# A change to a kernel

A Trainium2 kernel in raw Bass. Each change is traced through the code before it is run; then its result is given, and at the end why.

## The inputs

From the reference program:

~~~python
kernel_name = 'mk_perceiver_d2_seqx_r8_e801e3'
~~~

The reference program's inputs, by name, type and shape:

~~~text
x: float32 [1, 64, 128]
ctx_1024: float32 [1, 6272, 128]
L0_xattn_W: float32 [128, 128]
L0_xattn_b: float32 [128]
L0_attn_Wq: float32 [128, 128]
L0_attn_Wk: float32 [128, 128]
L0_attn_Wv: float32 [128, 128]
L0_attn_Wo: float32 [128, 128]
L0_attn_Wg1: float32 [128, 8]
L0_attn_Wg2: float32 [8, 128]
L0_attn_ln_w: float32 [128]
L0_attn_ln_b: float32 [128]
L0_ffn_attn_mask: bool [512, 512]
L0_ffn_Wg: float32 [128, 16]
L0_ffn_Wq: float32 [16, 128, 64]
L0_ffn_bq: float32 [16, 64]
L0_ffn_Wkv: float32 [16, 128, 128]
L0_ffn_bkv: float32 [16, 128]
L0_ffn_Wo: float32 [16, 64, 128]
L0_ffn_bo: float32 [128]
L0_ffn_ln_g: float32 [128]
L0_ffn_ln_b: float32 [128]
L1_xattn_qkv_w: float32 [384, 128]
L1_xattn_qkv_b: float32 [384]
L1_xattn_sa_out_w: float32 [128, 128]
L1_xattn_sa_out_b: float32 [128]
L1_xattn_in_proj_w: float32 [384, 128]
L1_xattn_in_proj_b: float32 [384]
L1_xattn_mha_out_w: float32 [128, 128]
L1_xattn_mha_out_b: float32 [128]
L1_xattn_lin1_w: float32 [512, 128]
L1_xattn_lin1_b: float32 [512]
L1_xattn_lin2_w: float32 [128, 512]
L1_xattn_lin2_b: float32 [128]
L1_xattn_ln1_g: float32 [128]
L1_xattn_ln1_b: float32 [128]
L1_xattn_ln2_g: float32 [128]
L1_xattn_ln2_b: float32 [128]
L1_xattn_ln3_g: float32 [128]
L1_xattn_ln3_b: float32 [128]
L1_attn_rms_w: float32 [128]
L1_attn_in_W: float32 [128, 512]
L1_attn_in_b: float32 [512]
L1_attn_conv_w: float32 [256, 4]
L1_attn_conv_b: float32 [256]
L1_attn_A_log: float32 [256, 16]
L1_attn_dbc_W: float32 [256, 48]
L1_attn_dbc_b: float32 [48]
L1_attn_dup_W: float32 [16, 256]
L1_attn_dup_b: float32 [256]
L1_attn_out_W: float32 [256, 128]
L1_attn_out_b: float32 [128]
L1_ffn_W_exp: float32 [128, 512]
L1_ffn_b_exp: float32 [512]
L1_ffn_up_weights: float32 [9, 256, 2, 2]
L1_ffn_up_bias: float32 [512]
L1_ffn_down_weights: float32 [9, 256, 2, 2]
L1_ffn_W_con: float32 [512, 128]
L1_ffn_b_con: float32 [128]
L1_ffn_down_bias: float32 [128]
~~~

## The kernel

This version passes the check below. Parts that the changes do not touch are left out, as marked.

~~~python
from contextlib import ExitStack
import numpy as np
import concourse.bass as bass
from concourse import mybir
T = 64
D = 128
M = 6272
TILES = M // D
CHUNK = 4
CHUNKS = -(-TILES // CHUNK)
HALF0 = 25
HALF1 = TILES - HALF0
H0, HD0 = 16, 8
H1, HD1 = 8, 16
PAIRS = H1 // 2
HV = HD1 + 1
CONSTANTS = 7
STEPS1 = PAIRS * CHUNKS
POOL_FROM = 44
LAG = CHUNKS + 3
N = 16
DI = 256
FF = 512
FB = FF // D
STAGES = 9
LO = 5
RING = 4
EPS = 1e-5
RMS_EPS = 1e-6
NORMS = ["x", "x1", "gated", "ffn", "tgt", "t1", "t2", "t3", "rms", "x4", "x5"]
FIRST = [("W0", D), ("ident", D), ("b0", 1), ("swap", D), ("pair_sum", D), ("stack", T), ("W0T", D)]
KV = [("WvT", D)]
MATS = [("Wq", D), ("Wk", D), ("Wv", D), ("Wg1", HD0), ("Wo", D), ("rotT", D), ("cosT", T), ("sinT", T),
# ... lines 34 to 36 left out
LATE = [("lin1T", FF), ("lin1_b", FB), ("lin2T", FB * D), ("rms_w", 1), ("in_W", 2 * DI), ("in_b", 4),
        ("conv_w", 8), ("conv_b", 2), ("A_log", 2 * N), ("dbc_W", 2 * 48), ("dup_b", 2), ("out_W", 2 * D),
        ("up_bias", FB)]
BFLY = [("exp", FF), ("conT", FF)]
PACKS = {"first": FIRST, "kv": KV, "mats": MATS, "late": LATE, "bfly": BFLY}
ROWS = ["b0", "sa_out_b", "mha_out_b", "lin2_b", "out_b", "b_con", "down_bias"]
WIDE = ["ffn_g", "ffn_b", "ln1_g", "ln1_b", "ln2_g", "ln2_b", "ln3_g", "ln3_b"]
SMALL = [("Wg2", D), ("dup_W", 2 * D), ("dt_b", 1), ("bc_b", 1), ("own", N), ("onesB", D), ("onesC", D),
         ("b_exp", 32), ("coef_lo", LO * 2 * 32), ("coef_hi", (STAGES - LO) * 2 * 16)]
def offsets(entries):
    at, out = 0, {}
    for name, width in entries:
        out[name] = (at, at + width)
        at += width
    return out, at
def build(nc, x_in, ctxT_in, ctxN_in, first_in, kv_in, mats_in, late_in, bfly_in, rows_in, wide_in, small_in, coef_in, out):
    f32 = mybir.dt.float32
    ACT = mybir.ActivationFunctionType
    ALU = mybir.AluOpType
    X = mybir.AxisListType.X
    ctx = ExitStack()
    with ctx:
        sems = {}
        def sem(name):
            if name not in sems:
                sems[name] = ctx.enter_context(nc.semaphore(name))
            return sems[name]
        def sb(name, *shape):
            return ctx.enter_context(nc.sbuf_tensor(name, list(shape), f32))
# ... lines 66 to 71 left out
        def of(p, name, lo=0, hi=None):
            a, b = place[p][name]
            return pack[p][:, a + lo:(a + hi if hi is not None else b)]
        def sm(name, rows):
            a, b = small_at[name]
            return small[0:rows, a:b]
        rows = sb("rows", 1, len(ROWS) * D)
        def row(name):
            i = ROWS.index(name)
            return rows[0:1, i * D:(i + 1) * D]
        wide = sb("wide", T, len(WIDE) * D)
        def wd(name):
            i = WIDE.index(name)
            return wide[:, i * D:(i + 1) * D]
        ident = of("first", "ident")
        ctxT = sb("ctxT", D, M)
        V = sb("V", D, TILES * H1 * HV + 16)
        v_parts = V[:, 0:TILES * H1 * HV].rearrange("p (t h d) -> p t h d", h=H1, d=HV)
        scoresA = sb("scoresA", D, M)
        big = sb("big", D, M)
        ctxN = big[:, :].rearrange("p (t c) -> p t c", c=D)
        scores = [scoresA, big]
        pT = sb("pT", D, 3, CHUNK * D)
        coefs = sb("coefs", D, RING, 2, FF)
# ... lines 96 to 98 left out
        LN = len(NORMS)
# ... lines 100 to 102 left out
        def nm(name):
            i = NORMS.index(name)
            return norm[:, i * D:(i + 1) * D]
        def nth(name):
            return sum(n not in ("ffn", "t3") for n in NORMS[:NORMS.index(name) + 1])
        x1, x2, x3, x4, x5, x6 = (sb(f"x{i}", T, D) for i in range(1, 7))
        used = [0]
        def after(_name, parts, *shape):
            n = int(np.prod(shape))
            flat = V[0:parts, used[0]:used[0] + n]
            used[0] += n
            assert used[0] <= M
            if len(shape) == 1:
                return flat
            names = "abc"[:len(shape)]
            return flat.rearrange(f"p ({' '.join(names)}) -> p {' '.join(names)}", **dict(zip(names, shape)))
        xnT = sb("xnT", D, 2, T)
        qWT, cp = sb("qWT", D, T), sb("cp", D, 1)
        cmax, lsum = sb("cmax", D, 8), sb("lsum", D, 8)
        nmax0, nmaxM, w0, l0, wl, rL, fac = (sb(n, D, 1) for n in ("nmax0", "nmaxM", "w0", "l0", "wl", "rL", "fac"))
        o_sc, attT = sb("o_sc", D, D), sb("attT", D, T)
        xn1T = sb("xn1T", D, 2, T)
        tanh_qk, s2, s2cos, s2sin, qk = (sb(n, D, 2, T) for n in ("tanh_qk", "s2", "s2cos", "s2sin", "qk"))
        q_heads = big[:, 0:H0 * T].rearrange("p (h n) -> p h n", h=H0)
        energy = big[:, 2048:2048 + H0 // 2 * T].rearrange("p (h n) -> p h n", h=H0 // 2)
        g1T, tanh_gate = sb("g1T", HD0, T), sb("tanh_gate", T, D)
        v_halves = sb("v_halves", D, 2, T)
        gated, yT = sb("gated", T, D), sb("yT", D, T)
        x2b, tgtT, vT, t1, z6T = sb("x2b", T, D), sb("tgtT", D, T), sb("vT", D, T), sb("t1", T, D), sb("z6T", D, T)
        xg, x_q, q_all = sb("xg", T, D), sb("x_q", T, D), sb("q_all", D, T)
        q_wide = sb("q_wide", D, H1, T)
        qk1 = sb("qk1", D, H1, T)
        cp1 = sb("cp1", D, PAIRS)
        run_max = sb("run_max", D, 2, CHUNK, D)
        tile_max = sb("tile_max", D, D)
        max1, minus1, rl1 = (sb(n, D, PAIRS) for n in ("max1", "minus1", "rl1"))
        shift_cols, shift = sb("shift_cols", D, D), sb("shift", D, 2, D)
        oS, ca, caT = sb("oS", D, 2, D), sb("ca", T, D), sb("caT", D, T)
        t2, z7T, x7g, x7, hT, t3, x3b = after("t2", T, D), after("z7T", D, T), after("x7g", T, D), after("x7", T, D), after("hT", D, FB, T), after("t3", T, D), sb("x3b", T, D)
        hmT = after("hmT", D, T)
        pad = sb("pad", D, 2, T + 3)
        xc, tanh_xc, xs2 = after("xc", D, 2, T), after("tanh_xc", D, 2, T), after("xs2", D, 2, T)
        gT, tanh_g, gs2 = after("gT", D, 2, T), after("tanh_g", D, 2, T), after("gs2", D, 2, T)
        dtT, bcT = after("dtT", N, T), after("bcT", 2 * N, T)
        bc_own = big[0:2 * N, 0:N * T].rearrange("p (n t) -> p n t", n=N)
        z, zneg, ez, lz, zpos, delta, dx = (after(n, D, 2, T) for n in ("z", "zneg", "ez", "lz", "zpos", "delta", "dx"))
        expA = sb("expA", D, 2, N)
        dA, Bx, hs = (ctxT[:, i * 2 * N * T:(i + 1) * 2 * N * T].rearrange("p (b n t) -> p b n t", b=2, n=N) for i in range(3))
        decay = scoresA[:, 0:2 * N * T].rearrange("p (b n t) -> p b n t", b=2, n=N)
        hC = scoresA[:, 2 * N * T:4 * N * T].rearrange("p (b n t) -> p b n t", b=2, n=N)
        c_rows = big[:, N * T:2 * N * T].rearrange("p (n t) -> p n t", n=N)
        y, yg, xr = after("y", D, 2, T), after("yg", D, 2, T), after("xr", T, D)
        x6T, h6T, gl6 = after("x6T", D, T), after("h6T", D, FB, T), after("gl6", D, FB, T)
        hidden = {"up": [of("bfly", "exp"), sb("upB", D, FF)[:]], "dn": [of("bfly", "conT"), sb("dnB", D, FF)[:]]}
        partner = sb("partner", D, FF)
        wup, wdn = hidden["up"][STAGES % 2], after("wdn", D, FB, D)
        b_lo, b_hi = [sm("b_exp", 16), sb("b_lo", 16, 32)[:]], [sb("b_hiA", 32, 16)[:], sb("b_hiB", 32, 16)[:]]
        b_partner = sb("b_partner", 32, 32)
        beff = after("beff", D, FB)
        PS = ctx.enter_context(nc.psum_tensor("PS", [D, 8, 512], f32))
        S_BANKS, T_BANKS, O_BANKS, F_BANKS = (0, 1, 6, 2), (2, 3), (4, 7), (5, 6)
        def width(c):
            return min(CHUNK, TILES - CHUNK * c) * D
        STEPS = [("up", k) for k in range(STAGES)] + [("dn", k) for k in reversed(range(STAGES))]
        def by_pool(n):
            return n >= POOL_FROM and n % 4 == 3
        def shifts(n):
            pool_ = sum(by_pool(i) for i in range(n + 1))
            return n + 1 - pool_, pool_
        def by_tile(ap):
            return ap.rearrange("p (t q) -> p t q", q=D)
        def shift_of(n):
            g, c = divmod(n, CHUNKS)
            return shift[:, g % 2:g % 2 + 1, :].to_broadcast([D, width(c) // D, D])
        def chunk1(n):
            g, c = divmod(n, CHUNKS)
            return scores[g % 2][:, 512 * c:512 * c + width(c)]
        def ctxT_pieces(j):
            a = HALF0 * D
            return (1024 * j, min(1024 * j + 1024, a)), (a + 1024 * j, min(a + 1024 * j + 1024, M))
        def ctxN_pieces(j):
            return (8 * j, min(8 * j + 8, HALF0)), (HALF0 + 8 * j, min(HALF0 + 8 * j + 8, TILES))
        block = ctx.enter_context(nc.Block())
        @block.sync
        def _(sp):
            sp.dma_start(x[:], x_in).then_inc(sem("x_in"), 16)
            sp.dma_start(pack["first"][:], first_in).then_inc(sem("first_in"), 16)
            for j in range(4):
# ... lines 191 to 203 left out
            sp.dma_start(wide[:], wide_in).then_inc(sem("wide_in"), 16)
            sp.dma_start(pack["late"][:], late_in).then_inc(sem("late_in"), 16)
            for i in range(2 * STAGES):
                if i >= RING:
                    sp.wait_ge(sem("coefs_used"), i - RING + 1)
                sp.dma_start(coefs[:, i % RING, :, :].rearrange("p j f -> p (j f)"), coef_in[i:i + 1, :].to_broadcast([D, 2 * FF])).then_inc(sem(f"coefs_in{i % RING}"), 16)
            sp.wait_ge(sem("x6"), 1)
            sp.dma_start(out, x6[:]).then_inc(sem("stored"), 16)
            sp.wait_ge(sem("stored"), 16)
        @block.gpsimd
        def _(pool):
            def rsqrt(name):
                i = NORMS.index(name)
                pool.wait_ge(sem("var_ready"), i + 1)
                pool.tensor_tensor(rstd[:, i:i + 1], var_eps[:, i:i + 1], half_power[:], ALU.pow).then_inc(sem("rstd_ready"), 1)
            steps = [0]
            def link(ins):
                steps[0] += 1
                ins.then_inc(sem("pool_step"), 1)
                pool.wait_ge(sem("pool_step"), steps[0])
            def butterfly(dst, src, t, coef, stride):
                def half(ap, h):
                    return ap.rearrange("p (n h s) -> p n h s", h=2, s=stride)[:, :, h, :]
                for h in range(2):
                    link(pool.tensor_tensor(half(t, h), half(src, 1 - h), half(coef[:, 1, :], h), ALU.mult))
                link(pool.tensor_tensor(dst, src, coef[:, 0, :], ALU.mult))
                link(pool.tensor_tensor(dst, dst, t, ALU.add))
            stages = iter(enumerate(STEPS))
            def stage(n=1):
                for _ in range(n):
                    i, (which, k) = next(stages)
                    bufs, m = hidden[which], i % STAGES
                    pool.wait_ge(sem(f"coefs_in{i % RING}"), 16 * (i // RING + 1))
                    butterfly(bufs[(m + 1) % 2], bufs[m % 2], partner[:], coefs[:, i % RING], 1 << k)
                    pool.sem_inc(sem("coefs_used"), 1)
# ... lines 239 to 255 left out
            rsqrt("tgt")
            rsqrt("t1")
            pool.wait_ge(sem("normed"), nth("t1"))
            link(pool.tensor_tensor(xg[:], nm("t1"), wd("ln1_g"), ALU.mult))
            pool.tensor_tensor(x_q[:], xg[:], wd("ln1_b"), ALU.add).then_inc(sem("x_q"), 1)
            pool.tensor_tensor(x3b[:], x3[:], wd("ln3_b"), ALU.add).then_inc(sem("x3b"), 1)
            stage(2)
            pool.wait_ge(sem("b_hi"), 1)
            hi = sm("coef_hi", 32).rearrange("p (k j f) -> p k j f", k=STAGES - LO, j=2)
            for k in range(STAGES - LO):
                butterfly(b_hi[(k + 1) % 2], b_hi[k % 2], b_partner[:, 0:16], hi[:, k], 1 << k)
            pool.sem_inc(sem("b_up"), 1)
            stage(STAGES - 3)
            pool.sem_inc(sem("up_done"), 1)
            stage(STAGES - 3)
            for m in range(STEPS1):
                if by_pool(m):
                    pool.wait_ge(sem("shift"), m // CHUNKS + 1)
                    pool.wait_ge(sem("s1_out"), m + 1)
                    pool.wait_ge(sem("run_max"), m + 1)
                    t = by_tile(chunk1(m))
                    pool.tensor_tensor(t, t, shift_of(m), ALU.add).then_inc(sem("shifted_pool"), 1)
            stage(1)
            rsqrt("t2")
            pool.wait_ge(sem("normed"), nth("t2"))
            link(pool.tensor_tensor(x7g[:], nm("t2"), wd("ln2_g"), ALU.mult))
            pool.tensor_tensor(x7[:], x7g[:], wd("ln2_b"), ALU.add).then_inc(sem("x7"), 1)
            rsqrt("t3")
            rsqrt("rms")
            rsqrt("x4")
            pool.wait_ge(sem("normed"), nth("x4"))
            pool.tensor_tensor(xr[:], nm("x4"), x4[:], ALU.add).then_inc(sem("xr"), 1)
            stage(2)
            pool.sem_inc(sem("dn_done"), 1)
            pool.wait_ge(sem("delta"), 1)
            pool.wait_ge(sem("expA"), 1)
            pool.tensor_tensor(dA[:, 1], delta[:, 1:2, :].to_broadcast([D, N, T]), expA[:, 1, :].unsqueeze(2).to_broadcast([D, N, T]), ALU.mult).then_inc(sem("dA1"), 1)
            pool.wait_ge(sem("scanned"), 1)
            for h in range(2):
                n = slice(h * N // 2, (h + 1) * N // 2)
                pool.wait_ge(sem("c_rows"), h + 1)
                pool.tensor_tensor(hC[:, 0, n], c_rows[:, n], hs[:, 0, n], ALU.mult).then_inc(sem("hC0"), 1)
            rsqrt("x5")
        @block.scalar
        def _(act):
            A = act.activation
            fills = iter(range(CHUNKS))
            def fill(n=1):
                for _ in range(n):
                    c = next(fills)
                    act.wait_ge(sem("fill"), c + 1)
                    A(v_parts[:, c * CHUNK:c * CHUNK + width(c) // D, :, 0:HD1], PS[:, F_BANKS[c % 2], 0:width(c)].rearrange("p (t h d) -> p t h d", h=H1, d=HD1),
                      ACT.Copy).then_inc(sem("fill_out"), 1)
            act.wait_ge(sem("nmax0"), 1)
            for j in range(7):
                P, w = (D, 512) if j < 6 else (T, D)
                s = scoresA[0:P, 512 * j:512 * j + w]
                A(s, s, ACT.Exp, bias=nmax0[0:P], accum_out=lsum[0:P, j:j + 1]).then_inc(sem("exp0"), 1)
            act.wait_ge(sem("nmaxM"), 1)
            A(w0[:], nmax0[:], ACT.Exp, scale=-1.0, bias=nmaxM[:]).then_inc(sem("w0"), 1)
            fill(2)
            act.wait_ge(sem("qkT"), 1)
            A(tanh_qk[:], PS[:, 0, 0:2 * T].rearrange("p (a n) -> p a n", a=2), ACT.Tanh, scale=0.5).then_inc(sem("tanh_qk"), 1)
            act.wait_ge(sem("g1"), 1)
            A(g1T[:], PS[0:HD0, 1, 0:T], ACT.Copy).then_inc(sem("g1T"), 1)
            act.wait_ge(sem("v0"), 1)
            act.wait_ge(sem("constants"), CONSTANTS)
            for h in range(2):
                P = slice(T * h, T * h + T)
                A(v_halves[P, h, :], PS[P, 2, T * h:T * h + T], ACT.Copy).then_inc(sem("v_halves"), 1)
            act.wait_ge(sem("gate"), 1)
            A(tanh_gate[:], PS[0:T, 7, 256:256 + D], ACT.Tanh, scale=0.5).then_inc(sem("tanh_gate"), 1)
            fill(8)
            act.wait_ge(sem("v1"), 1)
            A(vT[:], PS[:, 1, 0:T], ACT.Identity, bias=of("mats", "sa_bv")).then_inc(sem("vT"), 1)
            fill(3)
            act.wait_ge(sem("late_in"), 16)
            A(expA[:].rearrange("p b n -> p (b n)"), of("late", "A_log"), ACT.Exp).then_inc(sem("expA"), 1)
            act.wait_ge(sem("b_turned"), 1)
            A(b_hi[0], PS[0:32, 7, 384:400], ACT.Copy).then_inc(sem("b_hi"), 1)
            for n in range(STEPS1 + LAG + 1):
                if n < STEPS1:
                    act.wait_ge(sem("s1"), n + 1)
                    if n >= 2 * CHUNKS:
                        act.wait_ge(sem("pv"), n - 2 * CHUNKS + 1)
                    A(chunk1(n), PS[:, S_BANKS[n % 4], 0:width(n % CHUNKS)], ACT.Copy).then_inc(sem("s1_out"), 1)
                if n > LAG:
                    m = n - LAG - 1
                    by_dve, pooled = shifts(m)
                    if by_pool(m):
                        act.wait_ge(sem("shifted_pool"), pooled)
                    else:
                        act.wait_ge(sem("shifted"), by_dve)
                    A(chunk1(m), chunk1(m), ACT.Exp).then_inc(sem("exp1"), 1)
            act.wait_ge(sem("lin1_b"), 1)
            for b in (2, 3):
                A(hT[:, b, :], PS[:, 1, T * (b - 2):T * (b - 1)], ACT.Relu, bias=of("late", "lin1_b", b, b + 1)).then_inc(sem("h_act"), 1)
            act.wait_ge(sem("gate1"), 1)
            for b in range(2):
                A(gT[:, b, :], PS[:, 1, T * b:T * b + T], ACT.Identity, bias=of("late", "in_b", 2 + b, 3 + b)).then_inc(sem("gT"), 1)
            act.wait_ge(sem("gT"), 2)
            A(tanh_g[:], gT[:], ACT.Tanh, scale=0.5).then_inc(sem("tanh_g"), 1)
            act.wait_ge(sem("xc"), 1)
            A(tanh_xc[:], xc[:], ACT.Tanh, scale=0.5).then_inc(sem("tanh_xc"), 1)
            act.wait_ge(sem("dt_low"), 1)
            A(dtT[:], PS[0:N, 2, 0:T], ACT.Identity, scale=0.5, bias=sm("dt_b", N)).then_inc(sem("dtT"), 1)
            act.preload_act_table_set("natural_log_exp_and_others")
            act.wait_ge(sem("zneg"), 1)
            A(ez[:], zneg[:], ACT.Exp).then_inc(sem("ez"), 1)
            act.wait_ge(sem("ez"), 1)
            A(lz[:], ez[:], ACT.Ln, bias=1.0).then_inc(sem("lz"), 1)
            for b in range(2):
                act.wait_ge(sem(f"dA{b}"), 1)
                A(decay[:, b, :, 1:T], dA[:, b, :, 1:T], ACT.Exp, scale=-1.0).then_inc(sem("decay"), 1)
            for h in range(2):
                act.wait_ge(sem("c_wide"), h + 1)
                A(c_rows[:, h * N // 2:(h + 1) * N // 2, :], PS[:, 2 + h, :].rearrange("p (n t) -> p n t", t=T), ACT.Copy).then_inc(sem("c_rows"), 1)
            act.wait_ge(sem("dn_turned"), 1)
            A(wdn[:, :, :], PS[:, 7, :].rearrange("p (b c) -> p b c", b=FB), ACT.Copy).then_inc(sem("wdn"), 1)
            act.preload_act_table(ACT.Gelu)
            act.wait_ge(sem("beff"), 1)
            act.wait_ge(sem("h6"), 1)
            for b in range(FB):
                A(gl6[:, b, :], PS[:, 0, T * b:T * b + T], ACT.Gelu, bias=beff[:, b:b + 1]).then_inc(sem("gelu"), 1)
        @block.vector
        def _(dve):
            steps = [0]
            def link(ins):
                steps[0] += 1
                ins.then_inc(sem("dve_step"), 1)
                dve.wait_ge(sem("dve_step"), steps[0])
            def variance(name, src, scale=1.0, eps=EPS):
                i = NORMS.index(name)
                link(dve.bn_stats(stats[:, 6 * i:6 * i + 6], src))
                link(dve.bn_aggr(mv[:, 2 * i:2 * i + 2], stats[:, 6 * i:6 * i + 6]))
                dve.tensor_scalar(var_eps[:, i:i + 1], mv[:, 2 * i + 1:2 * i + 2], scale, eps, ALU.mult, ALU.add).then_inc(sem("var_ready"), 1)
            def normalise(name, src, mean_of=None):
                i, m = NORMS.index(name), NORMS.index(mean_of or name)
                dve.wait_ge(sem("rstd_ready"), i + 1)
                dve.tensor_scalar(nm(name), src, mv[:, 2 * m:2 * m + 1], rstd[:, i:i + 1], ALU.subtract, ALU.mult).then_inc(sem("normed"), 1)
            def layer_norm(name, src):
                variance(name, src)
                normalise(name, src)
            def norm_onto(name, dst, src, gain, base):
                i = NORMS.index(name)
                link(dve.scalar_tensor_tensor(nm(name), src, mv[:, 2 * i:2 * i + 1], gain, ALU.subtract, ALU.mult))
                dve.wait_ge(sem("rstd_ready"), i + 1)
                link(dve.scalar_tensor_tensor(dst, nm(name), rstd[:, i:i + 1], base, ALU.mult, ALU.add))
            dve.memset(v_parts[:, :, :, HD1:HV], 1.0).then_inc(sem("constants"), 1)
# ... lines 405 to 412 left out
            dve.wait_ge(sem("norm_turned"), 1)
            dve.tensor_copy(xnT[:], PS[:, 7, 0:T].unsqueeze(1).to_broadcast([D, 2, T])).then_inc(sem("norm_columns"), 1)
            dve.wait_ge(sem("qW"), 1)
            dve.tensor_copy(qWT[:], PS[:, 7, 64:64 + T]).then_inc(sem("qWT"), 1)
            link(dve.tensor_copy(cp[:], PS[:, 7, 128:129]))
            for j in range(7):
                P, w = (D, 512) if j < 6 else (T, D)
                dve.wait_ge(sem("s0"), j + 1)
                dve.tensor_scalar(scoresA[0:P, 512 * j:512 * j + w], PS[0:P, S_BANKS[j % 2], 0:w], cp[0:P], None,
# ... lines 422 to 427 left out
            for c in range(7):
                w = 512 if c < 6 else D
                dve.wait_ge(sem("turned0"), c + 1)
                if c >= 3:
# ... lines 432 to 448 left out
            dve.wait_ge(sem("norm_turned"), 2)
            dve.tensor_copy(xn1T[:], PS[:, 4, 0:T].unsqueeze(1).to_broadcast([D, 2, T])).then_inc(sem("norm_columns"), 1)
            dve.wait_ge(sem("tanh_qk"), 1)
            dve.scalar_tensor_tensor(s2[:], tanh_qk[:], 1.0, PS[:, 0, 0:2 * T].rearrange("p (a n) -> p a n", a=2), ALU.add, ALU.mult).then_inc(sem("s2"), 1)
            dve.wait_ge(sem("s2"), 1)
            link(dve.tensor_tensor(s2cos[:], s2[:], of("mats", "cosT").unsqueeze(1).to_broadcast([D, 2, T]), ALU.mult))
            dve.wait_ge(sem("rotated"), 1)
            link(dve.tensor_tensor(s2sin[:], PS[:, 3, 0:2 * T].rearrange("p (a n) -> p a n", a=2), of("mats", "sinT").unsqueeze(1).to_broadcast([D, 2, T]), ALU.mult))
            link(dve.tensor_tensor(qk[:], s2cos[:], s2sin[:], ALU.add))
            for h in range(2):
                dve.tensor_tensor(q_heads[:, 8 * h:8 * h + 8, :], qk[:, 0:1, :].to_broadcast([D, 8, T]),
                                  of("mats", "head", 8 * h, 8 * h + 8).unsqueeze(2).to_broadcast([D, 8, T]), ALU.mult).then_inc(sem("q_heads"), 1)
            dve.wait_ge(sem("energy"), 1)
            dve.tensor_tensor(energy[:, :, :], PS[:, 0, :].rearrange("p (h n) -> p h n", h=8),
                              of("mats", "causal").unsqueeze(1).to_broadcast([D, 8, T]), ALU.mult).then_inc(sem("masked"), 1)
            dve.wait_ge(sem("tanh_gate"), 1)
            dve.wait_ge(sem("lin_att"), 1)
# ... lines 466 to 487 left out
            link(dve.tensor_scalar(q_all[:], PS[:, 4, 256:256 + T], of("mats", "bq"), None, ALU.add))
            dve.tensor_tensor(q_wide[:, 2:H1, :], q_all[:].unsqueeze(1).to_broadcast([D, H1 - 2, T]),
                              of("mats", "head1", 2, H1).unsqueeze(2).to_broadcast([D, H1 - 2, T]), ALU.mult).then_inc(sem("q_wide"), 1)
            def queries(h):
                dve.wait_ge(sem("qk1"), h + 1)
                cols = slice(0, 2) if h == 0 else slice(2, H1)
                dve.tensor_copy(qk1[:, cols, :], PS[:, 2 + h, 0:(2 if h == 0 else 6) * T].rearrange("p (h n) -> p h n", n=T)).then_inc(sem("qk1_out"), 1)
                dve.tensor_copy(cp1[:, 0:1] if h == 0 else cp1[:, 1:PAIRS], PS[:, 2 + h, 480:481] if h == 0 else PS[:, 2 + h, 481:484]).then_inc(sem("cp1"), 1)
            queries(0)
            dve.wait_ge(sem("cp1"), 1)
            for n in range(STEPS1 + LAG + 6):
# ... lines 499 to 504 left out
                if 1 <= n <= STEPS1:
# ... lines 506 to 508 left out
                    if c == 0:
                        dve.tensor_copy(m, s).then_inc(sem("run_max"), 1)
                    else:
                        dve.wait_ge(sem("run_max"), n - 1)
                        dve.tensor_tensor(m, m, s, ALU.max).then_inc(sem("run_max"), 1)
# ... lines 514 to 519 left out
                if c == 0 and 1 <= g <= PAIRS:
                    dve.wait_ge(sem("max_turned"), g)
                    link(dve.tensor_reduce(max1[:, g - 1:g], PS[:, 3, 0:D], X, ALU.max))
                    link(dve.tensor_scalar(minus1[:, g - 1:g], max1[:, g - 1:g], cp1[:, g - 1:g], -1.0, ALU.add, ALU.mult))
                    dve.tensor_scalar(shift_cols[:], minus1[:, g - 1:g].to_broadcast([D, D]), cp1[:, g - 1:g], None, ALU.add).then_inc(sem("shift_cols"), 1)
                if c == 1 and 1 <= g <= PAIRS:
                    dve.wait_ge(sem("shift_rows"), g)
                    dve.tensor_copy(shift[:, (g - 1) % 2, :], PS[:, 3, D:2 * D]).then_inc(sem("shift"), 1)
                done, late = divmod(n - LAG - CHUNKS - 2, CHUNKS)
                if 0 <= done < PAIRS and late == 1:
                    dve.wait_ge(sem("pv"), (done + 1) * CHUNKS)
                    dve.tensor_copy(oS[:, done % 2, :], PS[:, O_BANKS[done % 2], 0:D]).then_inc(sem("oS"), 1)
                if 0 <= done < PAIRS and late == 3:
                    dve.wait_ge(sem("heads"), done + 1)
                    link(dve.reciprocal(rl1[:, done:done + 1], PS[:, 5, HD1:HV]))
                    for p in range(2):
                        P = slice(T * p, T * p + T)
# ... lines 537 to 545 left out
            dve.wait_ge(sem("b_columns"), 1)
            dve.tensor_tensor(beff[:], PS[:, 6, 0:FB], of("late", "up_bias"), ALU.add).then_inc(sem("beff"), 1)
            dve.wait_ge(sem("norm_turned"), 6)
            dve.tensor_scalar(z7T[:], PS[:, 2, 0:T], of("mats", "ln2_g"), of("mats", "ln2_b"), ALU.mult, ALU.add).then_inc(sem("norm_columns"), 1)
            dve.wait_ge(sem("lin1_a"), 1)
            for b in (0, 1):
                dve.tensor_scalar(hT[:, b, :], PS[:, 0, T * b:T * b + T], of("late", "lin1_b", b, b + 1), 0.0, ALU.add, ALU.max).then_inc(sem("h_dve"), 1)
            dve.wait_ge(sem("ff"), 1)
            dve.wait_ge(sem("x7"), 1)
# ... lines 555 to 563 left out
            dve.wait_ge(sem("rmsT"), 1)
            dve.tensor_scalar(hmT[:], PS[:, 2, 256:256 + T], of("late", "rms_w"), None, ALU.mult).then_inc(sem("hmT"), 1)
            dve.wait_ge(sem("x_in1"), 1)
            dve.wait_ge(sem("constants"), CONSTANTS)
            for b in range(2):
                dve.tensor_scalar(pad[:, b, 3:3 + T], PS[:, 0, T * b:T * b + T], of("late", "in_b", b, b + 1), None, ALU.add).then_inc(sem("pad"), 1)
            dve.wait_ge(sem("pad"), 2)
            for k in range(4):
                for b in range(2):
                    w = of("late", "conv_w", 4 * b + k, 4 * b + k + 1)
                    if k == 0:
                        ins = dve.tensor_scalar(xc[:, b, :], pad[:, b, 0:T], w, of("late", "conv_b", b, b + 1), ALU.mult, ALU.add)
                    else:
                        ins = dve.scalar_tensor_tensor(xc[:, b, :], pad[:, b, k:k + T], w, xc[:, b, :], ALU.mult, ALU.add)
                    ins.then_inc(sem("taps"), 1)
                dve.wait_ge(sem("taps"), 2 * k + 2)
            dve.sem_inc(sem("xc"), 1)
            dve.wait_ge(sem("tanh_g"), 1)
            dve.scalar_tensor_tensor(gs2[:], tanh_g[:], 1.0, gT[:], ALU.add, ALU.mult).then_inc(sem("gs2"), 1)
            dve.wait_ge(sem("tanh_xc"), 1)
            dve.scalar_tensor_tensor(xs2[:], tanh_xc[:], 1.0, xc[:], ALU.add, ALU.mult).then_inc(sem("xs2"), 1)
            dve.memset(decay[:, :, :, 0:1], 0.0).then_inc(sem("decay_zero"), 1)
            dve.wait_ge(sem("bc"), 1)
            link(dve.tensor_scalar(bcT[:], PS[0:2 * N, 3, 0:T], 0.5, sm("bc_b", 2 * N), ALU.mult, ALU.add))
            def bc_half(h):
                n = slice(h * N // 2, (h + 1) * N // 2)
                dve.tensor_tensor(bc_own[:, n, :], bcT[:].unsqueeze(1).to_broadcast([2 * N, N // 2, T]),
                                  sm("own", 2 * N)[:, n].unsqueeze(2).to_broadcast([2 * N, N // 2, T]), ALU.mult).then_inc(sem("bc_own"), 1)
            bc_half(0)
            dve.wait_ge(sem("dt"), 1)
            for b in range(2):
                dve.tensor_scalar(z[:, b, :], PS[:, 4, T * b:T * b + T], of("late", "dup_b", b, b + 1), None, ALU.add).then_inc(sem("z"), 1)
            dve.wait_ge(sem("z"), 2)
            dve.scalar_tensor_tensor(zneg[:], z[:], -1.0, z[:], ALU.mult, ALU.min).then_inc(sem("zneg"), 1)
            bc_half(1)
            link(dve.tensor_scalar(zpos[:], z[:], 0.0, None, ALU.max))
            dve.wait_ge(sem("xs2"), 1)
            dve.wait_ge(sem("lz"), 1)
            dve.tensor_tensor(delta[:], zpos[:], lz[:], ALU.add).then_inc(sem("delta"), 1)
            dve.wait_ge(sem("delta"), 1)
            dve.wait_ge(sem("expA"), 1)
            dve.tensor_tensor(dA[:, 0], delta[:, 0:1, :].to_broadcast([D, N, T]), expA[:, 0, :].unsqueeze(2).to_broadcast([D, N, T]), ALU.mult).then_inc(sem("dA0"), 1)
            link(dve.scalar_tensor_tensor(dx[:], delta[:], 0.5, xs2[:], ALU.mult, ALU.mult))
            dve.wait_ge(sem("b_wide"), 2)
            dve.wait_ge(sem("decay_zero"), 1)
            for b in range(2):
                link(dve.tensor_tensor(Bx[:, b], PS[:, 0:2, :].rearrange("p k (n t) -> p (k n) t", t=T), dx[:, b:b + 1, :].to_broadcast([D, N, T]), ALU.mult))
                dve.wait_ge(sem("decay"), b + 1)
                flat = [a[:, b].rearrange("p n t -> p (n t)") for a in (hs, decay, Bx)]
                dve.tensor_tensor_scan(flat[0], flat[1], flat[2], 0.0, ALU.mult, ALU.add).then_inc(sem("scanned"), 1)
            dve.wait_ge(sem("gs2"), 1)
            for b in range(2):
                if b == 0:
                    dve.wait_ge(sem("hC0"), 2)
                else:
                    dve.wait_ge(sem("scanned"), 2)
                    dve.wait_ge(sem("c_rows"), 2)
                    link(dve.tensor_tensor(hC[:, b], c_rows, hs[:, b], ALU.mult))
                link(dve.reduce_sum(y[:, b, :], hC[:, b].rearrange("p n t -> p t n"), X))
                dve.scalar_tensor_tensor(yg[:, b, :], y[:, b, :], 0.5, gs2[:, b, :], ALU.mult, ALU.mult).then_inc(sem("yg"), 1)
            dve.wait_ge(sem("ssm"), 1)
            dve.wait_ge(sem("xr"), 1)
            link(dve.tensor_tensor(x5[:], PS[0:T, 4, 256:256 + D], xr[:], ALU.add))
            layer_norm("x5", x5[:])
            dve.wait_ge(sem("norm_turned"), 7)
            dve.tensor_copy(x6T[:], PS[:, 1, 0:T]).then_inc(sem("norm_columns"), 1)
            dve.wait_ge(sem("ff6"), 1)
            dve.tensor_tensor(x6[:], PS[0:T, 2, 128:128 + D], x5[:], ALU.add).then_inc(sem("x6"), 1)
        @block.tensor
        def _(pe):
            mm = pe.matmul
            def turn(out_, in_):
                return pe.transpose(out_, in_, ident[0:T, 0:T])
            fills = iter(range(CHUNKS))
            def fill(n=1):
                for _ in range(n):
                    c = next(fills)
                    if c >= 2:
                        pe.wait_ge(sem("fill_out"), c - 1)
                    if c == 0:
                        pe.wait_ge(sem("kv_in"), 16)
                        for j in range(4):
                            pe.wait_ge(sem(f"ctxT_in{j}"), 32 if j < 3 else 16)
                    for t in range(width(c) // D):
                        tile = CHUNK * c + t
                        ins = mm(PS[:, F_BANKS[c % 2], D * t:D * t + D], ctxT[:, D * tile:D * tile + D], of("kv", "WvT"), start=True, stop=True)
                    ins.then_inc(sem("fill"), 1)
            pe.wait_ge(sem("first_in"), 16)
            pe.wait_ge(sem("normed"), nth("x"))
# ... lines 653 to 657 left out
            for j in range(7):
                pe.wait_ge(sem(f"ctxT_in{j // 2}"), 32 if j < 6 else 16)
                if j >= 2:
                    pe.wait_ge(sem("s0_out"), j - 1)
                bank = PS[:, S_BANKS[j % 2], :]
                if j < 6:
                    a = HALF0 * D + 512 * j
                    mm(bank[0:T, :], qWT[:], ctxT[:, 512 * j:512 * j + 512], start=True, stop=True)
                    mm(bank[T:D, :], qWT[:], ctxT[:, a:a + 512], start=True, stop=True).then_inc(sem("s0"), 1)
                else:
                    mm(bank[0:T, 0:D], qWT[:], ctxT[:, 512 * j:512 * j + D], start=True, stop=True).then_inc(sem("s0"), 1)
            pe.wait_ge(sem("nmax0"), 1)
            mm(PS[:, 7, 130:131], of("first", "swap"), nmax0[:], start=True, stop=True).then_inc(sem("nmax_other"), 1)
            pe.wait_ge(sem("constants"), CONSTANTS)
            for c in range(8):
# ... lines 673 to 679 left out
                if c >= 1:
                    pe.wait_ge(sem("pT0"), c)
                    j = (c - 1) // 2
                    pe.wait_ge(sem(f"ctxN_in{j}"), 32 if j < 3 else 16)
                    for t in range(CHUNK * (c - 1), min(CHUNK * c, HALF0)):
                        w = pT[:, (c - 1) % 3, (t % CHUNK) * D:(t % CHUNK + 1) * D]
# ... lines 686 to 694 left out
            pe.wait_ge(sem("ones_ready"), 1)
            mm(PS[0:T, 3, 256:256 + D], ones[:], row("b0"), start=True, stop=False)
            pe.wait_ge(sem("attT"), 1)
            mm(PS[0:T, 3, 256:256 + D], attT[:], of("first", "W0T"), start=False, stop=True).then_inc(sem("xattn"), 1)
            fill(2)
            pe.wait_ge(sem("mats_in"), 16)
# ... lines 701 to 734 left out
            mm(PS[:, 1, 0:T], of("mats", "saWvT"), tgtT[:], start=True, stop=True).then_inc(sem("v1"), 1)
            mm(PS[0:T, 2, 128:128 + D], ones[:], row("sa_out_b"), start=True, stop=False)
            pe.wait_ge(sem("vT"), 1)
            mm(PS[0:T, 2, 128:128 + D], vT[:], of("mats", "sa_outT"), start=False, stop=True).then_inc(sem("sa"), 1)
            fill(3)
            pe.wait_ge(sem("normed"), nth("t1"))
# ... lines 741 to 748 left out
            def score(n):
                g, c = divmod(n, CHUNKS)
                if n == 3:
                    pe.wait_ge(sem("cp1"), 1)
                if n == CHUNKS:
                    pe.wait_ge(sem("qk1_out"), 2)
                if n >= 4:
                    pe.wait_ge(sem("s1_out"), n - 3)
                for t in range(width(c) // D):
                    a = 512 * c + D * t
                    ins = mm(PS[:, S_BANKS[n % 4], D * t:D * t + D], ctxT[:, a:a + D], qk1[:, 2 * g:2 * g + 2, :].rearrange("p a n -> p (a n)"), start=True, stop=True)
                ins.then_inc(sem("s1"), 1)
            def apply_weights(n):
                g, c = divmod(n, CHUNKS)
                pe.wait_ge(sem("exp1"), n + 1)
                if g >= 2 and c == 0:
                    pe.wait_ge(sem("oS"), g - 1)
                for p in range(2):
                    for t in range(width(c) // D):
                        tile = CHUNK * c + t
                        a = (tile * H1 + 2 * g + p) * HV
                        ins = mm(PS[32 * t:32 * t + 32, O_BANKS[g % 2], T * p:T * p + T], V[:, a:a + 32], chunk1(n)[:, D * t + T * p:D * t + T * p + T],
                                 start=(c == 0 and p == 0), stop=(p == 1 and tile + CHUNK >= TILES))
                ins.then_inc(sem("pv"), 1)
# ... lines 773 to 776 left out
            for n in range(STEPS1 + LAG + 6):
# ... lines 778 to 793 left out
                if c == 1 and 1 <= g <= PAIRS:
                    pe.wait_ge(sem("shift_cols"), g)
                    mm(PS[:, 3, D:2 * D], shift_cols[:], ident, start=True, stop=True).then_inc(sem("shift_rows"), 1)
                done, late = divmod(n - LAG - CHUNKS - 2, CHUNKS)
                if 0 <= done < PAIRS and late == 2:
                    pe.wait_ge(sem("oS"), done + 1)
                    if done:
# ... lines 801 to 803 left out
            turn(PS[:, 0, 0:T], ca[:]).then_inc(sem("caT"), 1)
            mm(PS[0:T, 1, 256:256 + D], ones[:], row("mha_out_b"), start=True, stop=False)
            pe.wait_ge(sem("caT_out"), 1)
            mm(PS[0:T, 1, 256:256 + D], caT[:], of("mats", "mha_outT"), start=False, stop=True).then_inc(sem("mha"), 1)
            pe.wait_ge(sem("b_up"), 1)
            b_up = b_hi[(STAGES - LO) % 2]
# ... lines 810 to 816 left out
            for b in (2, 3, 0, 1):
                ins = mm(PS[:, b // 2, T * (b % 2):T * (b % 2) + T], of("late", "lin1T", D * b, D * b + D), z7T[:], start=True, stop=True)
                if b % 2:
                    ins.then_inc(sem("lin1_b" if b == 3 else "lin1_a"), 1)
            mm(PS[0:T, 2, 128:128 + D], ones[:], row("lin2_b"), start=True, stop=False)
            pe.wait_ge(sem("h_act"), 2)
            pe.wait_ge(sem("h_dve"), 2)
            for b in range(FB):
                ins = mm(PS[0:T, 2, 128:128 + D], hT[:, b, :], of("late", "lin2T", D * b, D * b + D), start=False, stop=(b == FB - 1))
            ins.then_inc(sem("ff"), 1)
            pe.wait_ge(sem("normed"), nth("rms"))
            turn(PS[:, 2, 256:256 + T], nm("rms")).then_inc(sem("rmsT"), 1)
            pe.wait_ge(sem("hmT"), 1)
            for b in range(4):
                ins = mm(PS[:, b // 2, T * (b % 2):T * (b % 2) + T], of("late", "in_W", D * b, D * b + D), hmT[:], start=True, stop=True)
                if b % 2:
                    ins.then_inc(sem("x_in1" if b == 1 else "gate1"), 1)
            pe.wait_ge(sem("xs2"), 1)
            dbc = of("late", "dbc_W").rearrange("p (b j) -> p b j", b=2)
            for b in range(2):
                ins = mm(PS[0:N, 2, 0:T], dbc[:, b, 0:N], xs2[:, b, :], start=(b == 0), stop=(b == 1))
            ins.then_inc(sem("dt_low"), 1)
            for b in range(2):
                ins = mm(PS[0:2 * N, 3, 0:T], dbc[:, b, N:3 * N], xs2[:, b, :], start=(b == 0), stop=(b == 1))
            ins.then_inc(sem("bc"), 1)
            pe.wait_ge(sem("dtT"), 1)
            for b in range(2):
                ins = mm(PS[:, 4, T * b:T * b + T], sm("dup_W", N)[:, D * b:D * b + D], dtT[:], start=True, stop=True)
            ins.then_inc(sem("dt"), 1)
            own = bc_own.rearrange("p n t -> p (n t)")
            for name, bank, done in (("onesB", 0, "b_wide"), ("onesC", 2, "c_wide")):
                for h in range(2):
                    pe.wait_ge(sem("bc_own"), h + 1 if bank == 0 else 2)
                    mm(PS[:, bank + h, :], sm(name, 2 * N), own[:, 512 * h:512 * h + 512], start=True, stop=True).then_inc(sem(done), 1)
            pe.wait_ge(sem("dn_done"), 1)
            for b in range(FB):
                ins = pe.transpose(PS[:, 7, D * b:D * b + D], hidden["dn"][STAGES % 2][:, D * b:D * b + D], ident)
            ins.then_inc(sem("dn_turned"), 1)
            pe.wait_ge(sem("z"), 2)
            mm(PS[0:T, 4, 256:256 + D], ones[:], row("out_b"), start=True, stop=False)
            for b in range(2):
                pe.wait_ge(sem("yg"), b + 1)
                ins = mm(PS[0:T, 4, 256:256 + D], yg[:, b, :], of("late", "out_W", D * b, D * b + D), start=False, stop=(b == 1))
            ins.then_inc(sem("ssm"), 1)
            pe.wait_ge(sem("normed"), nth("x5"))
            turn(PS[:, 1, 0:T], nm("x5")).then_inc(sem("norm_turned"), 1)
            mm(PS[0:T, 2, 128:128 + D], ones[:], row("b_con"), start=True, stop=False)
            mm(PS[0:T, 2, 128:128 + D], ones[:], row("down_bias"), start=False, stop=False)
            pe.wait_ge(sem("up_done"), 1)
            pe.wait_ge(sem("norm_columns"), 7)
            for b in range(FB):
                ins = mm(PS[:, 0, T * b:T * b + T], wup[:, D * b:D * b + D], x6T[:], start=True, stop=True)
            ins.then_inc(sem("h6"), 1)
            pe.wait_ge(sem("wdn"), 1)
            for b in range(FB):
                pe.wait_ge(sem("gelu"), b + 1)
                ins = mm(PS[0:T, 2, 128:128 + D], gl6[:, b, :], wdn[:, b, :], start=False, stop=(b == FB - 1))
            ins.then_inc(sem("ff6"), 1)
def shape_constants():
    eye = np.eye(D, dtype=np.float32)
    c = {"ident": eye, "swap": np.roll(eye, T, axis=0)}
    c["pair_sum"] = np.tile(np.eye(T, dtype=np.float32), (2, 2))
    c["stack"] = np.tile(np.eye(T, dtype=np.float32), (2, 1))
    inv = 1.0 / np.float32(10000.0) ** (np.arange(0, HD0, 2, dtype=np.float32) / np.float32(HD0))
    ang = np.arange(T, dtype=np.float32)[:, None] * inv[None, :].astype(np.float32)
    c["cosT"] = np.tile(np.cos(ang).T, (2 * H0, 1))
    c["sinT"] = np.tile(np.sin(ang).T, (2 * H0, 1))
    rot = np.zeros((D, D), np.float32)
    for i in range(D):
        rot[i, i + 4 if i % 8 < 4 else i - 4] = -1.0 if i % 8 < 4 else 1.0
    c["rotT"] = rot.T
    r = np.arange(D)
    c["head"] = (r[:, None] // HD0 == np.arange(H0)[None, :]).astype(np.float32)
    c["causal"] = (r[:, None] % T <= np.arange(T)[None, :]).astype(np.float32) * np.float32(0.125)
    c["head1"] = (r[:, None] // HD1 == np.arange(H1)[None, :]).astype(np.float32) * np.float32(HD1 ** -0.5)
    c["sumsel"] = np.tile(np.eye(32, dtype=np.float32), (4, 1))
    n = np.arange(2 * N)
    c["own"] = (n[:, None] % N == np.arange(N)[None, :]).astype(np.float32)
    c["onesB"] = np.repeat((n[:, None] < N).astype(np.float32), D, axis=1)
    c["onesC"] = np.repeat((n[:, None] >= N).astype(np.float32), D, axis=1)
    return c
def stage_weights(w, turned):
    f = np.arange(FF)
    out = np.empty((STAGES, 2, FF), w.dtype)
    for k in range(STAGES):
        s = 1 << k
        pair, second = (f // (2 * s)) * s + f % s, (f // s) % 2
        out[k, 0] = w[k, pair, second, second]
        i, j = (1 - second, second) if turned else (second, 1 - second)
        out[k, 1] = w[k, pair, i, j]
    return out
def kernel(**inputs):
# ... lines 909 to 912 left out
    def col(v):
        return v.reshape(-1, D).T
    def blocks(w):
        return w.reshape(-1, D, w.shape[1]).transpose(1, 0, 2).reshape(D, -1)
    in_proj, in_proj_b = a["L1_xattn_in_proj_w"], a["L1_xattn_in_proj_b"]
    up_w, dn_w = stage_weights(a["L1_ffn_up_weights"], False), stage_weights(a["L1_ffn_down_weights"], True)
    coef_lo = up_w[:LO].reshape(LO, 2, 16, 32).transpose(2, 0, 1, 3).reshape(16, -1)
    coef_hi = up_w[LO:].reshape(STAGES - LO, 2, 16, 32).transpose(3, 0, 1, 2).reshape(32, -1)
    conv = a["L1_attn_conv_w"]
    values = dict(c)
    values.update({
# ... lines 924 to 933 left out
        "conv_w": blocks(conv), "conv_b": col(a["L1_attn_conv_b"]), "A_log": blocks(a["L1_attn_A_log"]),
        "dbc_W": blocks(a["L1_attn_dbc_W"]), "dup_b": col(a["L1_attn_dup_b"]), "out_W": blocks(a["L1_attn_out_W"]),
        "up_bias": col(a["L1_ffn_up_bias"]),
        "exp": a["L1_ffn_W_exp"], "conT": a["L1_ffn_W_con"].T,
# ... lines 938 to 956 left out
    }
    nc = bacc.Bacc("TRN2", target_bir_lowering=False, num_devices=1)
    arrays = {k: np.ascontiguousarray(v) for k, v in arrays.items()}
    aps = {k: nc.dram_tensor(k, v.shape, mybir.dt.from_np(v.dtype), kind="ExternalInput").ap() for k, v in arrays.items()}
    out = nc.dram_tensor("out", (T, D), mybir.dt.float32, kind="ExternalOutput").ap()
# ... lines 962 to 965 left out
~~~

## The check

Each version is built for the chip and then run in the instruction-level simulator with its race detector on. The run must end, and the outputs must be finite and agree with the reference within bounds. A version can fail by a data race, a semaphore race, a deadlock, NaN or inf, wrong values, a read of memory that it has not written, or a refusal by the build. The simulator fills memory that was never written with NaN and refuses most reads of bytes that still belong to an earlier tile.

## Change 1, to the kernel above

~~~diff
--- before.py
+++ after.py
@@ -150,6 +150,7 @@
         dA, Bx, hs = (ctxT[:, i * 2 * N * T:(i + 1) * 2 * N * T].rearrange("p (b n t) -> p b n t", b=2, n=N) for i in range(3))
         decay = scoresA[:, 0:2 * N * T].rearrange("p (b n t) -> p b n t", b=2, n=N)
         hC = scoresA[:, 2 * N * T:4 * N * T].rearrange("p (b n t) -> p b n t", b=2, n=N)
+        b_rows = big[:, 2 * N * T:3 * N * T].rearrange("p (n t) -> p n t", n=N)
         c_rows = big[:, N * T:2 * N * T].rearrange("p (n t) -> p n t", n=N)
         y, yg, xr = after("y", D, 2, T), after("yg", D, 2, T), after("xr", T, D)
         x6T, h6T, gl6 = after("x6T", D, T), after("h6T", D, FB, T), after("gl6", D, FB, T)
@@ -290,6 +291,11 @@
             pool.wait_ge(sem("delta"), 1)
             pool.wait_ge(sem("expA"), 1)
             pool.tensor_tensor(dA[:, 1], delta[:, 1:2, :].to_broadcast([D, N, T]), expA[:, 1, :].unsqueeze(2).to_broadcast([D, N, T]), ALU.mult).then_inc(sem("dA1"), 1)
+            pool.wait_ge(sem("dx"), 1)
+            for h in range(2):
+                n = slice(h * N // 2, (h + 1) * N // 2)
+                pool.wait_ge(sem("b_rows"), h + 1)
+                pool.tensor_tensor(Bx[:, 1, n], b_rows[:, n], dx[:, 1:2, :].to_broadcast([D, N // 2, T]), ALU.mult).then_inc(sem("Bx1"), 1)
             pool.wait_ge(sem("scanned"), 1)
             for h in range(2):
                 n = slice(h * N // 2, (h + 1) * N // 2)
@@ -364,6 +370,9 @@
             A(ez[:], zneg[:], ACT.Exp).then_inc(sem("ez"), 1)
             act.wait_ge(sem("ez"), 1)
             A(lz[:], ez[:], ACT.Ln, bias=1.0).then_inc(sem("lz"), 1)
+            for h in range(2):
+                act.wait_ge(sem("b_wide"), h + 1)
+                A(b_rows[:, h * N // 2:(h + 1) * N // 2, :], PS[:, h, :].rearrange("p (n t) -> p n t", t=T), ACT.Copy).then_inc(sem("b_rows"), 1)
             for b in range(2):
                 act.wait_ge(sem(f"dA{b}"), 1)
                 A(decay[:, b, :, 1:T], dA[:, b, :, 1:T], ACT.Exp, scale=-1.0).then_inc(sem("decay"), 1)
@@ -603,16 +612,20 @@
             dve.wait_ge(sem("delta"), 1)
             dve.wait_ge(sem("expA"), 1)
             dve.tensor_tensor(dA[:, 0], delta[:, 0:1, :].to_broadcast([D, N, T]), expA[:, 0, :].unsqueeze(2).to_broadcast([D, N, T]), ALU.mult).then_inc(sem("dA0"), 1)
-            link(dve.scalar_tensor_tensor(dx[:], delta[:], 0.5, xs2[:], ALU.mult, ALU.mult))
-            dve.wait_ge(sem("b_wide"), 2)
+            dve.scalar_tensor_tensor(dx[:], delta[:], 0.5, xs2[:], ALU.mult, ALU.mult).then_inc(sem("dx"), 1)
+            dve.wait_ge(sem("dx"), 1)
+            dve.wait_ge(sem("b_rows"), 2)
             dve.wait_ge(sem("decay_zero"), 1)
             for b in range(2):
-                link(dve.tensor_tensor(Bx[:, b], PS[:, 0:2, :].rearrange("p k (n t) -> p (k n) t", t=T), dx[:, b:b + 1, :].to_broadcast([D, N, T]), ALU.mult))
+                if b == 1:
+                    dve.wait_ge(sem("Bx1"), 2)
+                else:
+                    link(dve.tensor_tensor(Bx[:, b], b_rows, dx[:, b:b + 1, :].to_broadcast([D, N, T]), ALU.mult))
                 dve.wait_ge(sem("decay"), b + 1)
                 flat = [a[:, b].rearrange("p n t -> p (n t)") for a in (hs, decay, Bx)]
                 dve.tensor_tensor_scan(flat[0], flat[1], flat[2], 0.0, ALU.mult, ALU.add).then_inc(sem("scanned"), 1)
             dve.wait_ge(sem("gs2"), 1)
-            for b in range(2):
+            for b in (1, 0):
                 if b == 0:
                     dve.wait_ge(sem("hC0"), 2)
                 else:
@@ -854,9 +867,9 @@
             ins.then_inc(sem("dn_turned"), 1)
             pe.wait_ge(sem("z"), 2)
             mm(PS[0:T, 4, 256:256 + D], ones[:], row("out_b"), start=True, stop=False)
-            for b in range(2):
-                pe.wait_ge(sem("yg"), b + 1)
-                ins = mm(PS[0:T, 4, 256:256 + D], yg[:, b, :], of("late", "out_W", D * b, D * b + D), start=False, stop=(b == 1))
+            for b in (1, 0):
+                pe.wait_ge(sem("yg"), 2 - b)
+                ins = mm(PS[0:T, 4, 256:256 + D], yg[:, b, :], of("late", "out_W", D * b, D * b + D), start=False, stop=(b == 0))
             ins.then_inc(sem("ssm"), 1)
             pe.wait_ge(sem("normed"), nth("x5"))
             turn(PS[:, 1, 0:T], nm("x5")).then_inc(sem("norm_turned"), 1)
~~~

### Trace

**Step 1. The diff, hunk by hunk.**
- Views: `b_rows = big[:, 2 * N * T:3 * N * T]`, columns 2048 to 3072 of `big`, shape [128, 16, 64].
- Pool: after `dA1` it waits `dx` >= 1, then per half waits `b_rows` >= h+1 and writes `Bx[:, 1, n]`, incrementing the new semaphore `Bx1`.
- ACT: after `lz` and before `decay`, two copies from PSUM banks 0 and 1 into `b_rows`, each after `b_wide` >= h+1 and each incrementing `b_rows`.
- DVE: `dx` gets its own semaphore in place of `link`. The `b_wide` wait becomes `b_rows` >= 2. `Bx[:, 0]` is built from SBUF, and for b=1 there is a wait `Bx1` >= 2.
- DVE: the last loop runs b = 1, then 0.
- PE: the `out_W` loop runs b = 1, then 0, with waits `2 - b` and stop at b == 0.

**Step 2. Who else uses columns 2048 to 3072 of `big`?** `bc_own` covers 0 to 1024 and `c_rows` 1024 to 2048, so neither overlaps. `energy` covers 2048 to 2560 and belongs to the first part. `big` also holds the scores of odd groups g = 1 and 3, where `chunk1` touches these columns at c = 4 and 5.

The last such users are the score copies and exponentials (ACT itself), the maxima (DVE), the shifts (DVE or Pool) and the `apply_weights` matmuls (PE). Does ACT's write come after all of them?
- ACT waits `shifted_pool` or `shifted` before each exponential.
- PE waits `exp1` before each matmul that reads a chunk.
- ACT's new copy waits `b_wide`, which PE increments on `mm(PS[:, bank + h, :], ...)`, far behind those matmuls. The Trainium skill's TensorE page states that matmuls start and complete in program order, so that increment covers the earlier reads.
- The maxima increment `run_max`, which is waited before the shift.

The write is ordered behind all of them.

**Step 3. PSUM banks 0 and 1.** PE writes bank 0 with `b_wide` reaching 1 and bank 1 with it reaching 2. ACT at h=0 waits 1 and reads only bank 0 while PE may be writing bank 1; at h=1 it waits 2 and reads bank 1. No bank is shared at one time.

PE continues to banks 2 and 3 (`c_wide`), 7 (`dn_turned`) and 4 (`out_b`). The next writes to banks 1 and 0 are `turn(PS[:, 1, 0:T], nm("x5"))` and the `wup` matmuls, after `normed` for x5. DVE reaches that increment only past `dve.wait_ge(sem("b_rows"), 2)`, so both ACT reads have completed. The dropped DVE read takes its `b_wide` wait with it, and DVE no longer reads those banks at that point. The bank question closes on that `b_rows` wait.

**Step 4. Can the four engines wait in a circle?**
- DVE issues `bc_half(0)`, `z`, `zneg`, `bc_half(1)`, then waits `lz`. Both `bc_own` increments precede that wait.
- PE's `b_wide` needs `bc_own` 1 and 2, both available; `b_wide` stands before PE's `dn_done` wait.
- ACT does `ez`, `lz`, then the two copies, needing only `b_wide`.
- DVE writes `delta`, `dA0`, `dx`, then waits `b_rows` 2 from ACT. `dA0` precedes this wait, so ACT's `decay` 0 can go on.
- Pool increments `dn_done`, passes `delta` and `expA`, increments `dA1`, then waits `dx` and `b_rows`. `dA1` precedes the new waits, so ACT's `decay` 1 does not depend on them.
- DVE b=0: product, `decay` >= 1, scan (`scanned` 1). DVE b=1: `Bx1` >= 2 from Pool, `decay` >= 2, scan (`scanned` 2).
- Pool passes `scanned` 1 and waits `c_rows` from ACT, which comes after `decay`; `c_wide` needs only `bc_own` 2.

Every wait has an increment that precedes any dependence on it, so there is no cycle.

**Step 5. `Bx[:, 1]` moved to Pool.** `Bx` is i=1 of the `ctxT` views: columns 2048 to 4096, with b=1 at 3072 to 4096. `hs` is 4096 to 6144, within M = 6272. Pool's halves are n = 0..7 and 8..15, with shapes [128, 8, 64] for the output, `b_rows[:, n]` and the broadcast of `dx[:, 1:2, :]`. All three are SBUF operands, so the rule that GpSimd cannot touch PSUM is kept.

Are old reads of `ctxT` finished? The score matmuls precede `b_wide`, hence `b_rows`, hence this write. DVE meanwhile writes `Bx[:, 0]` (2048 to 3072) and scans it; the columns differ. Its scan of b=1 waits `Bx1` >= 2, both halves. `Bx1` is incremented only by Pool, twice. The Q7 cores are not ordered with one another, but neither half reads what the other wrote, and the later `hC0` products read DVE's and ACT's data. Nothing unordered remains here.

**Step 6. `dx`.** DVE writes it, increments `dx`, and itself waits `dx` >= 1 before its own product. That replaces `link`, whose removal also drops the `steps` increment along with its instruction increment, so the counter stays matched. Pool reads after `dx` >= 1. Its inputs are safe: `delta` and `xs2` are waited above.

**Step 7. ACT operands.** The source `PS[:, h, :]` is 512 fp32 = 8 × 64 and the destination slice is [128, 8, 64]. Copy is among the functions that the skill says every table set carries, so the preloaded set does not make it wrong.

**Step 8. DVE's `Bx[:, 0]`.** It now has two SBUF inputs, `b_rows` and `dx`, both starting at partition 0; the different-quadrant hazard does not arise. `b_rows` [128, 16, 64] agrees with `PS[:, 0:2, :]` merged as (k n): row n = 8k + n', as ACT's halves place it.

**Step 9. The reversed loops.** DVE b=1 first: `scanned` >= 2, `c_rows` >= 2, then `hC[:, 1]` from `hs[:, 1]`, linked, reduced, and `yg` becomes 1. Then b=0: `hC0` >= 2 from Pool, reduced, and `yg` becomes 2. Pool writes `hC[:, 0]` while DVE writes `hC[:, 1]`; these columns are disjoint.

PE for b=1 waits 2 - 1 = 1 and reads `yg[:, 1]`; for b=0 it waits 2 and reads `yg[:, 0]`. Each weight slice follows its b. The `ones` matmul still starts the group, and stop falls on the last, b=0. Only the order of the sum changes, which is rounding. `ssm` rides on the last matmul.

**Step 10. Semaphores and names.** `dx`, `b_rows` and `Bx1` each have one producing engine in the printed code, with thresholds in queue order. `b_wide` now has ACT as waiter, at values that one engine produces. Lines left out cannot be checked for the same names.

**Step 11. Weighing.** No fault was found. The riskiest new access is ACT's write of `b_rows` over old score columns of `big`; `act.wait_ge(sem("b_wide"), h + 1)` closes it, because PE's chain stands behind every earlier user. The forecast is that the version passes.

Verdict before the run: it passes the check (chance of passing: 93 in 100).

### Result

The version passed the check.

## Why change 1 passed

A near version failed with a data race:

~~~text
PsumBankConflict: PSUM bank conflict (core 0): DVE READ(PS) and the earlier Activation READ(PS) both use PSUM bank 0, partitions 0-31, and nothing orders them: the earlier instruction is Activation instruction #143 and engine DVE is only synchronized with Activation instructions through #142.
Prior Instruction I-737 : ACT Activation wait:S[b_wide]>=1 out=[dt.float32@big_set+2048:[[6272, 128], [1, 512]]] in=[dt.float32@PS_set:[[4096, 128], [1, 512]], 0, 1, 0] func=ActivationFunctionType.Copy  update:S[b_rows]++1
[cut]
~~~

From that version to this one:

~~~diff
--- before.py
+++ after.py
@@ -615,5 +615,5 @@
             dve.scalar_tensor_tensor(dx[:], delta[:], 0.5, xs2[:], ALU.mult, ALU.mult).then_inc(sem("dx"), 1)
             dve.wait_ge(sem("dx"), 1)
-            dve.wait_ge(sem("b_wide"), 2)
+            dve.wait_ge(sem("b_rows"), 2)
             dve.wait_ge(sem("decay_zero"), 1)
             for b in range(2):
@@ -621,5 +621,5 @@
                     dve.wait_ge(sem("Bx1"), 2)
                 else:
-                    link(dve.tensor_tensor(Bx[:, b], PS[:, 0:2, :].rearrange("p k (n t) -> p (k n) t", t=T), dx[:, b:b + 1, :].to_broadcast([D, N, T]), ALU.mult))
+                    link(dve.tensor_tensor(Bx[:, b], b_rows, dx[:, b:b + 1, :].to_broadcast([D, N, T]), ALU.mult))
                 dve.wait_ge(sem("decay"), b + 1)
                 flat = [a[:, b].rearrange("p n t -> p (n t)") for a in (hs, decay, Bx)]
~~~

The risky place is PSUM banks 0 and 1. The change adds an ACT reader there, `A(b_rows[:, h * N // 2:(h + 1) * N // 2, :], PS[:, h, :]...)`, and in the original kernel DVE read the same banks through `PS[:, 0:2, :]`, with no ACT read of the `b_wide` data.

The near version kept that DVE read behind `dve.wait_ge(sem("b_wide"), 2)`. That wait only says that PE has written; it says nothing about the ACT copies, which wait on the same semaphore. The message names the pair: a DVE read and the earlier Activation read I-737, which increments `b_rows`, on bank 0, partitions 0-31. DVE was synchronized with Activation only through #142, and the copy is #143.

This version waits `dve.wait_ge(sem("b_rows"), 2)` and takes its product from `b_rows` in SBUF, so DVE does not touch those banks there. The same wait puts the later PE writes of banks 1 and 0, which follow `normed` for x5, behind both copies.

The rule is in the message and in the Trainium skill's PSUM page: two engines may not access one bank and quadrant at once, reads against reads included, and ScalarE-read with VectorE-read was measured to raise the error on trn2. No chip run of this kernel is shown.

The trace in hindsight. The forecast was right. Step 3 decided it: it found that DVE had left banks 0 and 1 and that `b_rows` >= 2 covers both ACT reads. Step 11 ranked the reuse of `big` as the riskiest access, whereas the near version broke on the banks. Step 2 rested partly on left-out lines, since only Pool's `run_max` wait before a shift is printed, and step 10 left unseen uses of the new names open. The pass shows that the checker found no race or deadlock on these points in its run.

To carry over. When a second engine is given a read of a PSUM bank that another engine already reads, check that one read waits on the other's completion; a shared wait on the producer does not order the two readers.
